# A change to a kernel

A Trainium2 kernel in raw Bass. Each change is traced through the code before it is run; then its result is given, and at the end why.

## The inputs

From the reference program:

~~~python
kernel_name = 'mk_prb_d1_jaxref_r8_0222c1'
~~~

The reference program's inputs, by name, type and shape:

~~~text
L0_attn_q_input: float32 [4, 512, 256]
L0_attn_Wq: float32 [256, 256]
L0_attn_bq: float32 [256]
L0_attn_Wk: float32 [16, 256]
L0_attn_bk: float32 [16]
L0_attn_Wv: float32 [16, 256]
L0_attn_bv: float32 [16]
L0_attn_Wo: float32 [256, 256]
L0_attn_bo: float32 [256]
L0_ffn_w_router: float32 [256, 32]
L0_ffn_corr_bias: float32 [32]
L0_ffn_gate_w: float32 [32, 256, 176]
L0_ffn_up_w: float32 [32, 256, 176]
L0_ffn_down_w: float32 [32, 176, 256]
L0_ffn_sh_gate_w: float32 [256, 352]
L0_ffn_sh_up_w: float32 [256, 352]
L0_ffn_sh_down_w: float32 [352, 256]
~~~

## The kernel

This version passes the check below. Parts that the changes do not touch are left out, as marked.

~~~python
from contextlib import ExitStack
import numpy as np
import concourse.bass as bass
from concourse import mybir
F32 = mybir.dt.float32
BF16 = mybir.dt.bfloat16
F16 = mybir.dt.float16
U32 = mybir.dt.uint32
I32 = mybir.dt.int32
ALU = mybir.AluOpType
ACT = mybir.ActivationFunctionType
AX = mybir.AxisListType.X
P = 128
B, T, D = 4, 512, 256
NTOK = B * T
# ... lines 16 to 24 stand in the diff
VRK = K0 + HD
LAST = 2
NPB = 3
# ... lines 28 to 35 stand in the diff
ROUNDS = NSLOT // RS
assert NSLOT % RS == 0
TOKEN = D + E
ROW = TOKEN + 4
HUGE = 3e38
BIG = 1e30
EPS = 1e-5
SCALE = 0.25
ST_GROUP = 4
NG = NH // ST_GROUP
NPX = 4
NXN = 8
NY = 6
# ... lines 49 to 53 left out
SH = ((0, P), (P, P), (2 * P, 2 * M - 2 * P))
DIES = ((18, 21), (21, 25), (25, 27), (27, 30), (30, 31), (31, 32))
NPAD = 4
EARLY_ROUTING, EARLY_CLEARS = 10, 18
CLEARED = (NSLOT + NPAD - 1) // NPAD
COPIED = 4
ZEROED = NTOK // (NPAD * P)
INITS = COPIED + SUB * 2 + 2 * (SUB - 1) * ZEROED + IT
NIX = 2
NCP = 2
# ... lines 64 to 66 left out
class Once:
    def __init__(self, eng):
        self.eng, self.top = eng, {}
    def wait_ge(self, sem, value):
        if value > self.top.get(id(sem), 0):
            self.top[id(sem)] = value
            self.eng.wait_ge(sem, value)
class Chain:
    def __init__(self, sem):
        self.sem, self.n = sem, 0
    def mark(self, ins):
        ins.then_inc(self.sem, 1)
        self.n += 1
        return self.n
class Plan:
    def __init__(self):
        self.steps, self.nth, self.kinds = [], {}, {}
        self.used, self.last_of = {}, [None] * 8
        self.count = [0] * 9
        self.before = {}
# ... lines 87 to 90 left out
    def bank(self, key, *banks, speaker=None):
        self.before[key] = [u for u in dict.fromkeys(self.last_of[k] for k in banks) if u]
        speaker = banks[0] if speaker is None else speaker
        self.count[speaker] += 1
        self.used[key] = (speaker, self.count[speaker])
        for k in banks:
            self.last_of[k] = self.used[key]
# ... lines 98 to 128 left out
def attend_steps(streams):
    out, late, due = [], None, []
    for b in range(B):
# ... lines 132 to 139 left out
        for g in range(NG):
            for j in range(IT):
# ... lines 142 to 148 left out
                if late is not None:
                    out.append(("PV", *late))
                    if late[2] == IT - 1:
                        due = [[("heads", *late[:2])], []]
                        if late[1] == NG - 1:
                            due += [[("attT", late[0], 0)], [("attT", late[0], 1)]]
                filler()
                late = (b, g, j)
            if b + 2 < B:
                out.append(("stack", b + 2, g))
        assert done == [len(s) for _, _, s in streams[b]], (b, done)
    return out + [("PV", *late)]
def slots_of(j, n):
    return range(RS * j + 2 * n, RS * j + 2 * n + 2) if 0 <= j < ROUNDS else ()
def pairs_of(j):
    return range(2 * j, 2 * j + 2) if 0 <= j < ROUNDS else ()
def make_plan():
    steps = [("stats", 0), ("stats", 1), ("norm", 0), ("rows_act", 0), ("stats", 2), ("norm", 1), ("rows_act", 1),
             ("stats", 3)]
    first = [(0, KC), (0, 0), (0, 1)]
    steps += [("proj1", *u) for u in first] + [("norm", 2), ("norm", 3), ("rows", 2), ("rows", 3), ("stats", 4), ("stats", 5)]
    steps += [("proj2", *u) for u in first] + [("gate", 0, 0), ("up", 0, 0), ("norm", 4), ("rows", 4), ("stats", 6)]
    steps += [("proj3", *u) for u in first] + [("stack", 0, 0), ("gate", 0, 1), ("up", 0, 1), ("norm", 5), ("rows", 5)]
    steps += [("stats", 7), ("norm", 6), ("rows", 6), ("norm", 7), ("rows", 7), ("gated", 0, 0), ("gated", 0, 1), ("masks",)]
# ... lines 173 to 187 left out
    streams = [
        [(0, 36, max_steps(1) + [("clamp", 1)]), (37, 38, [("mrows", 1)]), (39, 40, [("max_out", 1)]), (1, 42, routing[EARLY_ROUTING:]),
         (2, 36, merged(merged(clears[EARLY_CLEARS:], [("copy", n) for n in range(COPIED)]),
                        [("zero", n) for n in range(2 * ZEROED)]))],
        [(0, 36, max_steps(2) + [("clamp", 2)]), (37, 38, [("mrows", 2)]), (39, 40, [("max_out", 2)]), (14, 46, [("down", 0, i) for i in range(IT)]),
         (3, 48, sends[:third]), (8, 48, load_steps(0, DIES[0][0]))],
        [(0, 36, max_steps(3) + [("clamp", 3)]), (37, 38, [("mrows", 3)]), (39, 40, [("max_out", 3)]), (14, 40, [("down", 1, i) for i in range(IT)]),
         (0, 48, sends[third:2 * third]), (43, 44, load_steps(*DIES[0]))],
        [(14, 26, [("down", 2, i) for i in range(IT)]), (0, 28, sends[2 * third:]), (1, 2, load_steps(*DIES[1])),
         (14, 15, load_steps(*DIES[2])), (27, 28, load_steps(*DIES[3])), (35, 36, load_steps(*DIES[4])),
         (16, 17, [("spread",)]), (20, 21, [("experts",)]), (38, 39, [("first_rows",)]), (46, 47, load_steps(*DIES[5]))],
    ]
    steps += attend_steps(streams)
    steps += [("sa", 0), ("heads", B - 1, NG - 1), ("sa", 1), *[("sb", i) for i in range(RS)],
              ("attT", B - 1, 0), ("attT", B - 1, 1)]
    plan = Plan()
    scores = maxes = singles = firsts = 0
    for kind, *a in steps:
        plan.add(kind, *a)
        if kind == "norm":
            for t in (2 * a[0], 2 * a[0] + 1):
                plan.bank(("norm", t), t % (4 if t < 8 else 2))
        elif kind in ("proj1", "values", "gate", "up"):
            plan.bank(("proj" if kind == "proj1" else kind, *a), 4 + firsts % 4)
            firsts += 1
        elif kind == "maxu" and a[0] == 0:
            plan.bank(("maxu", *a), 2 * (maxes % 2), 2 * (maxes % 2) + 1)
            maxes += 1
        elif kind in ("sa", "sb"):
            plan.bank((kind, *a), 2 * (kind == "sb") + a[0] % 2)
        elif kind in ("maxu", "down", "attT", "totals", "ranks", "experts"):
            plan.bank((kind, *a), S_BANKS[singles % 2])
            singles += 1
        elif kind in ("mrows", "heads"):
            plan.bank((kind, *a), X_BANK)
        elif kind == "S":
            plan.bank(("S", *a), 2 * (scores % 2), 2 * (scores % 2) + 1)
            scores += 1
        elif kind == "PV" and a[2] == 0:
            plan.bank(("O", a[0], a[1]), O_BANK, speaker=HEADS_SUM)
    for j in range(ROUNDS + 1):
        for n in range(2):
# ... lines 230 to 236 stand in the diff
            plan.bank(("sc", p), 4 + p % 2)
    for n in range(IT // 2):
        plan.bank(("tail", n), n)
    return plan
def build(nc, x, first, proj, tables, shared, sdn, wts, out):
    plan = make_plan()
    nth, used, before = plan.nth, plan.used, plan.before
    with ExitStack() as ctx:
        def sb(name, shape, dt=F32):
            return ctx.enter_context(nc.sbuf_tensor(name, shape, dt))
        def sbv(name, shape, dt=F32):
            return sb(name, shape, dt)[tuple(slice(None) for _ in shape)]
        def sem(name):
            return ctx.enter_context(nc.semaphore(name))
        def sems(name, n):
            return [sem(f"{name}{i}") for i in range(n)]
        weights = sb("weights", [P, E * WCOL])
        top = [E * WCOL - 37288]
        def carve(shape, dt=F32, parts=P):
            n = int(np.prod(shape))
            words = (n * mybir.dt.size(dt) + 31) // 32 * 8
            v = weights[0:parts, top[0]:top[0] + words]
# ... lines 259 to 266 left out
        def parted(whole, shapes):
            at, views = 0, []
            for shape in shapes:
                n = int(np.prod(shape))
                v = whole[:, at:at + n]
                views.append(v.rearrange("p (a b) -> p a b", b=shape[-1]) if len(shape) > 1 else v)
                at += n
            assert at == whole.shape[1]
            return views
        xnT = sb("xnT", [P, KC, NTOK])
        attT = sb("attT", [P, KC, NTOK])
        first_sb = sb("first_sb", [P, P + 8 + SUB + 1 + E])
        id_sb, col_sb, sub_sb, part_sb, iota_sb = parted(first_sb, ((P,), (8,), (SUB,), (1,), (E,)))
        ecol = sbv("ecol", [P, SUB])
        shared_sb = sb("shared_sb", [P, D + KC * D + KC * 4 * M])
        bo_sb, wo_sb, sgu_sb = parted(shared_sb, ((D,), (KC, D), (KC, 4 * M)))
        last_hidden = sbv("last_hidden", [P, len(SH), T])
        first_k = sbv("first_k", [P, T], BF16)
# ... lines 285 to 288 left out
        v_sb = sbv("v_sb", [P, NT, 2 * HD])
# ... lines 290 to 293 left out
        erow = slot_rows[0:1, 0:SUB * P].bitcast(I32).rearrange("p (q s) -> p q s", q=SUB)
        eid = slot_rows[:, SUB * P:SUB * P + NSLOT]
# ... lines 296 to 305 left out
        pexp_first = [carve([2, T]) for _ in range(NPX)]
# ... lines 307 to 334 left out
        ecmp = carve([SUB, E])
        ntile_raw = carve([2, E])
        assert top[0] >= DIES[0][0] * WCOL
        dies = []
        def until(start, *key):
            dies.append((start, top[0], key))
# ... lines 341 to 344 left out
        until(start, "down", 1, IT - 1)
# ... lines 346 to 349 left out
        ks = [first_k, carve([T], BF16), carve([T], BF16)]
        xn = carve([NXN, D])
        until(start, "attT", 2, 1)
        start = top[0]
        hidden += [carve([len(SH), T]), last_hidden]
        until(start, "down", 2, IT - 1)
# ... lines 356 to 359 left out
        assert top[0] == E * WCOL
        early_rows = attT[:, 0, 0:2 * T].rearrange("p (a b) -> p a b", a=2)
        o_sb = [xn[:, 0:4, :].rearrange("p (a b) d -> p a (b d)", a=2)] * (B - 1) + [early_rows]
        att = [xn[:, 4:8, :]] * (B - 1) + [attT[:, 1, 0:2 * T].rearrange("p (a b) -> p a b", a=IT)]
        sgu_flat = sgu_sb.rearrange("p a b -> p (a b)")
        ores = [sgu_flat[:, i * D:(i + 1) * D] for i in range(NOB)]
        pexp_later = [xnT[:, :, i * T:(i + 1) * T] for i in range(NPX)]
        slot_at = [0]
        xflat = xnT[:, :, :].rearrange("p a b -> p (a b)")
        def slot_view(n):
            v = xflat[:, slot_at[0]:slot_at[0] + n]
            slot_at[0] += n
            return v
# ... lines 373 to 387 stand in the diff
        k_d = nc.dram_tensor("k_d", [B, 3, HD, T], BF16).ap()
        xg_d = nc.dram_tensor("xg_d", [CLEARED * NPAD * P, ROW], F32).ap()
        acc_d = [nc.dram_tensor(f"acc_d{i}", [SUB * FULL, D], F32).ap() for i in range(2)]
        x_v = x.rearrange("(t p) d -> p t d", p=P)
        filled, emptied = sems("filled", 8), sems("emptied", 9)
        x_in = sems("x_in", len(X_CUTS))
        first_in, proj_in, tables_in, shared_in, sdn_in = [
            sem(n) for n in ("first_in", "proj_in", "tables_in", "shared_in", "sdn_in")]
        row_out, qk_out, max_in = sems("row_out", 4), sems("qk_out", NPB), sems("max_in", 2)
        stacked = [sems(f"stacked{b}_", NG) for b in range(B)]
        comb_out, init_in, cleared = sem("comb_out"), sem("init_in"), sem("cleared")
# ... lines 399 to 405 stand in the diff
        stats_done, rstd_done, norm_done, values_done = sem("stats_done"), sem("rstd_done"), sem("norm_done"), sem("values_done")
        high_done, mid_done = sem("high_done"), sem("mid_done")
        rest_done = {"dve": sem("rest_dve"), "pool": sem("rest_pool")}
        low_done = {"dve": sem("low_dve"), "pool": sem("low_pool")}
        clamp_done, mpart_done, pv_done = sem("clamp_done"), sem("mpart_done"), sem("pv_done")
        pairs_ready, gtop_done, masked_ready, mtop_done, selb_ready, comb_ready = [
            sem(n) for n in ("pairs_ready", "gtop_done", "masked_ready", "mtop_done", "selb_ready", "comb_ready")]
        ntile_done, below_ready, below_done, ends_ready, offs_ready = [
            sem(n) for n in ("ntile_done", "below_ready", "below_done", "ends_ready", "offs_ready")]
        slot_experts_done, spread_ready, places_ready, places_done, tokens_ready = [
            sem(n) for n in ("slot_experts_done", "spread_ready", "places_ready", "places_done", "tokens_ready")]
        pad_ready, sigmoid_done, silu_done = [sem(n) for n in ("pad_ready", "sigmoid_done", "silu_done")]
        proj_units = [s[1:] for s in plan.steps if s[0] == "proj1"]
        score_units = [s[1:] for s in plan.steps if s[0] == "S"]
# ... lines 420 to 435 left out
        def piece(h):
            return slice(h * NT * D // PIECES, (h + 1) * NT * D // PIECES)
        def part_of(a, q):
            n = SUB * a + q
            return weights[:, n * NT * D:(n + 1) * NT * D]
        def tokens_of(rows, h, n=1):
            b, t = TAIL_ORDER[h // 2], h % 2 * IT // 2
            return rows[b * T:(b + 1) * T, :].rearrange("(p t) d -> p (t d)", t=IT)[:, t * D:(t + n * IT // 2) * D]
        def load_parts(eng, w, q):
            for a in (1, 0):
                last = max(i for i in range(NSLOT) if acc_of(i) == a)
                w.wait_ge(added[last % NY], 16 * (last // NY + 1))
                k, n = used["sd", NSLOT - 1]
# ... lines 449 to 452 left out
        def sync_program(eng):
# ... lines 454 to 456 left out
            def rows(g):
# ... lines 458 to 468 left out
            def stack(b, g):
                heads = slice(0, NH)
# ... lines 471 to 473 left out
                if b >= 2:
                    heads = slice(g * ST_GROUP, (g + 1) * ST_GROUP)
# ... lines 476 to 494 left out
            def load(n):
                if n == 0:
                    for i in range(NPB):
                        w.wait_ge(qk_out[i], 16 * len(proj_units) // NPB)
                    k, m = used["up", B - 1, len(SH) - 1]
# ... lines 500 to 504 left out
                    w.wait_ge(init_in, 16 * INITS)
                    w.wait_ge(cleared, 16 * CLEARED)
                for start, end, key in dies:
                    if start < (n + 1) * WCOL and end > n * WCOL:
                        k, m = used[key]
                        w.wait_ge(filled[k], m)
                cols = slice(n * WCOL, (n + 1) * WCOL)
                eng.dma_start(weights[:, cols], wts[:, cols]).then_inc(loaded, 16)
            def store(b, i):
                k, n = used["down", b, i]
# ... lines 515 to 517 left out
            def load_rows(j):
# ... lines 519 to 521 left out
                elif j == 1:
                    w.wait_ge(pv_done, B * NG * IT)
                else:
# ... lines 525 to 527 left out
                    w.wait_ge(weight_done, j - 1)
                eng.dma_start(xg[j % 2], xg_d[RS * j * P:RS * (j + 1) * P, :].rearrange("(s p) c -> p s c", p=P)
                              ).then_inc(gathered[j % 2], 16)
            for kind, *a in plan.steps:
                if kind == "rows":
                    rows(*a)
# ... lines 534 to 539 left out
                elif kind == "copy":
                    r = slice(a[0] * NTOK // COPIED, (a[0] + 1) * NTOK // COPIED)
                    eng.dma_start(acc_d[1][r, :], x[r, :]).then_inc(init_in, 16)
                    if a[0] < 2:
                        for q in range(SUB):
                            eng.dma_start(acc_d[a[0]][q * FULL + NTOK:(q + 1) * FULL, :],
                                          pad_sb[:, 0, 0:D]).then_inc(init_in, 16)
                    t = (B - 1) * IT + a[0]
                    w.wait_ge(shared_in, 16)
                    eng.dma_start(acc_d[0][t * P:(t + 1) * P, :], bo_sb).then_inc(init_in, 16)
                elif kind == "zero":
                    at = FULL + a[0] // 2 * NPAD * P
                    eng.dma_start(acc_d[a[0] % 2][at:at + NPAD * P, :].rearrange("(p i) c -> p i c", i=NPAD),
                                  pad_sb[:, :, 0:D]).then_inc(init_in, 16)
# ... lines 554 to 561 left out
                elif kind == "down":
                    store(*a)
                elif kind == "first_rows":
# ... lines 565 to 572 left out
        def scalar_program(eng):
# ... lines 574 to 576 left out
            load_const(first_sb[:, :], first, first_in)
            load_const(proj_sb, proj, proj_in)
            def turned_tokens(g):
                for t in (2 * g, 2 * g + 1):
                    k, n = used["norm", t]
                    w.wait_ge(filled[k], n)
                    eng.copy(xnT[:, :, t * P:(t + 1) * P],
                             bank[:, k, 0:D].rearrange("p (a b) -> p a b", a=KC)).then_inc(emptied[k], 1)
            def rows(g):
# ... lines 586 to 589 left out
            def split_high(b, c):
# ... lines 591 to 603 left out
                else:
# ... lines 605 to 608 left out
                    eng.copy(vr_sb[0:HD + E, b % 2, :], bank[0:HD + E, k, :]).then_inc(emptied[k], 1)
                w.wait_ge(emptied[k], n)
                w.wait_ge(qk_out[i], 16 * (u // NPB))
                eng.copy(parts_sb[r:r + m, i, 0, :], q3).then_inc(high_done, 1)
            def split_mid(b, c):
# ... lines 614 to 616 left out
                eng.copy(parts_sb[r:r + m, i, 1, :], q32[r:r + m, i, :]).then_inc(mid_done, 1)
            def logits(b):
# ... lines 619 to 622 left out
                eng.copy(scores[:, b * IT:(b + 1) * IT, :], vr[:, :, HD:HD + E]).then_inc(emptied[k], 1)
            def sigmoids():
                k, n = used["values", B - 1]
# ... lines 626 to 639 left out
            def head_rows(b, g):
                at = b * NG + g
                if at >= 2:
                    k2, n2 = used["heads", (at - 2) // NG, (at - 2) % NG]
                    w.wait_ge(filled[k2], n2)
                w.wait_ge(pv_done, nth["PV", b, g, IT - 1])
                eng.copy(o_sb[b][:, g % 2, :], bank[:, O_BANK, :]).then_inc(emptied[HEADS_SUM], 1)
            def turned_heads(b, half):
                k, n = used["attT", b, half]
                w.wait_ge(filled[k], n)
                eng.copy(attT[:, :, b * T + half * 2 * P:b * T + (half + 1) * 2 * P].rearrange("p c (i t) -> p i c t", t=P),
# ... lines 651 to 665 left out
            def pair_turned(p):
# ... lines 667 to 671 left out
                eng.copy(xgT[p % 2], bank[:, k, :].rearrange("p (s a b) -> p s a b", s=2, a=KC)).then_inc(emptied[k], 1)
            def slot_silu(i):
                k, n = used["sb", i]
                if i >= 2:
                    k2, n2 = used["sb", i - 2]
                    w.wait_ge(emptied[k2], n2)
                w.wait_ge(filled[k], n)
                eng.activation(sg[i % 2], bank[:, k, 0:M], ACT.Silu).then_inc(silu_done, 1)
# ... lines 680 to 696 stand in the diff
                    if a[0] == 0:
                        load_const(shared_sb[:, :], shared, shared_in)
                    elif a[0] == 1:
                        load_const(tables_sb, tables, tables_in)
                        load_const(sdn_sb[:, :, :], sdn, sdn_in)
                elif kind == "rows_act":
                    rows(*a)
                elif kind == "proj1":
# ... lines 705 to 707 left out
                elif kind == "masks":
                    w.wait_ge(tables_in, 16)
                    eng.copy(mask_sb, masks32).then_inc(mask_ready, 1)
# ... lines 711 to 720 left out
                elif kind == "attT":
# ... lines 722 to 725 left out
                    max_rows(*a)
                elif kind == "sa":
                    pair_turned(*a)
                elif kind == "sb":
                    slot_silu(*a)
            for j in range(ROUNDS + 1):
                for n in range(2):
                    for i in slots_of(j, n) if j else ():
# ... lines 734 to 739 stand in the diff
                    pair_turned_hidden(p)
            load_parts(eng, w, 1)
        def vector_program(eng):
            w, own = Once(eng), Chain(dve_step)
            for i in range(3):
                eng.memset(ks[i][96:128, :], 1.0).then_inc(dve_ready, 1)
            own.mark(eng.memset(pad_flat, 0.0))
            def constants_ready():
# ... lines 748 to 763 left out
            def normalize(g):
                for t in (2 * g, 2 * g + 1):
# ... lines 766 to 771 left out
                    eng.tensor_scalar(xn[:, t % NXN, :], xin[:, t, :], mv[:, t, 0:1], rstd[:, t:t + 1],
                                      ALU.subtract, ALU.mult).then_inc(norm_done, 1)
# ... lines 774 to 785 left out
            def values(b):
# ... lines 787 to 790 left out
                eng.tensor_tensor(v_sb[:, b * IT:(b + 1) * IT, 0:HD], vr[:, :, 0:HD],
# ... lines 792 to 802 left out
            def clamp(b):
                k, n = used[max_steps(b)[-1]]
                w.wait_ge(emptied[k], n)
                eng.tensor_scalar(mx[:, b % 2], mx[:, b % 2], -BIG / 10, -1.0, ALU.max, ALU.mult).then_inc(clamp_done, 1)
            def max_parts(b):
                k, n = used["mrows", b]
                i, rows = b % 2, NH * IT
                w.wait_ge(filled[k], n)
                eng.tensor_copy(mrow[0:rows, 0, :], bank[0:rows, k, 0:P]).then_inc(emptied[k], 1)
# ... lines 812 to 814 left out
                own.mark(eng.tensor_copy(mpart[0:rows, i, 0, :], mrow[0:rows, 0, :]))
                w.wait_ge(dve_step, own.n)
                own.mark(eng.tensor_tensor(mrow[0:rows, 1, :], mrow[0:rows, 0, :], mpart[0:rows, i, 0, :], ALU.subtract))
                w.wait_ge(dve_step, own.n)
                own.mark(eng.tensor_copy(mpart[0:rows, i, 1, :], mrow[0:rows, 1, :]))
                w.wait_ge(dve_step, own.n)
                eng.tensor_tensor(mpart[0:rows, i, 2, :], mrow[0:rows, 1, :], mpart[0:rows, i, 1, :],
                                  ALU.subtract).then_inc(mpart_done, 1)
            def heads(b, g):
# ... lines 824 to 830 left out
                if 0 < b < B - 1:
                    k2, n2 = used["attT", b - 1, 1]
                    w.wait_ge(filled[k2], n2)
                w.wait_ge(dve_step, own.n)
                eng.tensor_tensor(att[b][:, :, g * 64:g * 64 + 64].rearrange("p i (h c) -> p i h c", h=ST_GROUP),
                                  o4[:, :, :, 0:HD], lrec[:, s].unsqueeze(3).to_broadcast([P, IT, ST_GROUP, HD]),
                                  ALU.mult).then_inc(emptied[k], 1)
# ... lines 838 to 849 left out
            def ranks():
# ... lines 851 to 855 left out
                own.mark(eng.tensor_scalar(ntile_raw[:, 0], cnt, (SR - 1) / 2, 1.0 / SR, ALU.add, ALU.mult))
# ... lines 857 to 860 left out
            def slot_experts():
                w.wait_ge(ends_ready, 1)
                w.wait_ge(first_in, 16)
                for q in range(SUB):
# ... lines 865 to 867 left out
                own.mark(eng.tensor_reduce(ecol[:, 0:SUB], ecmp, AX, ALU.add))
                w.wait_ge(dve_step, own.n)
                eng.tensor_scalar(ecol[:, 0:SUB], ecol[:, 0:SUB], float(E - 1), None, ALU.min).then_inc(slot_experts_done, 1)
            def spread_experts():
                w.wait_ge(slot_experts_done, 1)
                eng.tensor_copy(spread.rearrange("p (q r) -> p q r", q=SUB),
                                ecol[:, 0:SUB].unsqueeze(2).to_broadcast([P, SUB, SR])).then_inc(spread_ready, 1)
            def expert_numbers():
                k, n = used["experts",]
                w.wait_ge(filled[k], n)
                eng.tensor_copy(erow, bank[0:1, k, 0:SUB * P].rearrange("p (q s) -> p q s", q=SUB))
                eng.tensor_copy(eid, bank[:, k, SUB * P:SUB * P + NSLOT]).then_inc(emptied[k], 1)
            def places(n):
                k6 = slice(0, TOPK)
# ... lines 882 to 889 left out
            def gated(b, c):
# ... lines 891 to 894 left out
                eng.tensor_tensor(hidden[b][0:m, c, :], sh_act[0:m, u % 2, :], bank[0:m, k2, :],
                                  ALU.mult).then_inc(emptied[k2], 1)
            def with_bias(b, i):
                k, n = used["down", b, i]
                t = b * IT + i
                w.wait_ge(stored[t % NOB], 16 * (t // NOB))
                w.wait_ge(shared_in, 16)
                w.wait_ge(filled[k], n)
                eng.tensor_tensor(ores[t % NOB], bank[:, k, 0:D], bo_sb, ALU.add).then_inc(emptied[k], 1)
            def slot_gated(i):
                k, n = used["sb", i]
                if i >= RS:
# ... lines 907 to 913 stand in the diff
                    w.wait_ge(added[i % NY], 16 * (i // NY + 1))
                eng.tensor_scalar(index[:, j % NIX, :], xg[j % 2][:, :, TOKEN].bitcast(U32), part_sb, None, ALU.add)
                own.mark(eng.tensor_tensor(weight[:, j % NIX, :, 0:E], iota_sb.unsqueeze(1).to_broadcast([P, RS, E]),
                                           eid[:, RS * j:RS * (j + 1)].unsqueeze(2).to_broadcast([P, RS, E]), ALU.is_equal))
                w.wait_ge(dve_step, own.n)
                own.mark(eng.tensor_tensor(weight[:, j % NIX, :, 0:E], weight[:, j % NIX, :, 0:E],
                                           xg[j % 2][:, :, D:TOKEN], ALU.mult))
                w.wait_ge(dve_step, own.n)
                eng.tensor_reduce(weight[:, j % NIX, :, E], weight[:, j % NIX, :, 0:E], AX, ALU.add).then_inc(weight_done, 1)
            second = {}
            def second_gate_up(i):
                if i == 0:
                    k2, n2 = used["experts",]
                    w.wait_ge(emptied[k2], n2)
                    k2, n2 = used["down", B - 2, IT - 1]
                    w.wait_ge(filled[k2], n2)
                    for t in range((B - 1) * IT):
                        w.wait_ge(stored[t % NOB], 16 * (t // NOB + 1))
                    w.wait_ge(loaded, 16 * E)
                second[i] = eng.value_load(erow[0:1, 1, i:i + 1]) & (E - 1)
                if i >= NCP:
                    k, n = used["sb", i - NCP]
                    w.wait_ge(filled[k], n)
                eng.tensor_copy(second_gu[i % NCP], weights[:, bass.ds(second[i] * WCOL, GU)].rearrange(
                    "p (a b) -> p a b", a=KC)).then_inc(second_gu_done, 1)
            def second_down(i):
                if i == 1:
                    k, n = used["attT", B - 1, 1]
                    w.wait_ge(filled[k], n)
# ... lines 943 to 949 stand in the diff
                    statistics(*a)
                elif kind == "norm":
                    normalize(*a)
                elif kind == "proj2" and sub_by[tuple(a)] == "dve":
                    split_rest(*a)
                elif kind == "proj3" and sub_by[tuple(a)] == "dve":
                    split_low(*a)
# ... lines 957 to 988 left out
                elif kind == "experts":
# ... lines 990 to 995 left out
                elif kind == "down":
# ... lines 997 to 1002 left out
            for j in range(ROUNDS + 1):
                for n in range(2):
                    for i in slots_of(j, n) if j else ():
# ... lines 1006 to 1008 left out
                    for i in slots_of(j - 1, 1) if n == 0 else ():
# ... lines 1010 to 1012 left out
                for i in slots_of(j, 0):
                    second_down(i)
            def add_parts(a, h):
                w.wait_ge(part_in[a * PIECES + h // (a + 1) * (a + 1)], 16 * SUB)
                return eng.tensor_tensor(part_of(a, 0)[:, piece(h)], part_of(a, 0)[:, piece(h)], part_of(a, 1)[:, piece(h)], ALU.add)
            for h in range(PIECES):
                own.mark(add_parts(1, h))
                if TAIL_ORDER[h // 2] == B - 1:
# ... lines 1021 to 1029 left out
        def gpsimd_program(eng):
            w, own = Once(eng), Chain(pool_step)
            eng.memset(half_neg, -0.5).then_inc(pool_ready, 1)
            for v, value in ((v_sb, 1.0), (sfc, HUGE), (masked, HUGE), (gsum, HUGE), (comb_flat, 0.0)):
                eng.memset(v, value).then_inc(pool_ready, 1)
            def deviations(g):
                ts = slice(2 * g, 2 * g + 2)
# ... lines 1037 to 1060 left out
            def group_mask():
# ... lines 1062 to 1064 left out
                own.mark(eng.tensor_scalar(gsel[:, :, 0:G], gsel[:, :, 0:G], -1.0, BIG, ALU.add, ALU.mult))
# ... lines 1066 to 1068 left out
            def combine():
# ... lines 1070 to 1073 left out
                eng.tensor_tensor(comb[:, :, 0:E], sel, scores, ALU.mult).then_inc(comb_ready, 1)
            def offsets():
                w.wait_ge(ntile_done, 1)
                eng.tensor_tensor(cmp_a, ltri_sb, ntile.unsqueeze(1).to_broadcast([P, E, E]), ALU.mult).then_inc(below_ready, 1)
                w.wait_ge(below_done, 1)
                eng.tensor_tensor(ends, offs, ntile, ALU.add).then_inc(ends_ready, 1)
                eng.tensor_scalar(offs, offs, float(SR), 1.0, ALU.mult, ALU.add).then_inc(offs_ready, 1)
            def places():
# ... lines 1082 to 1086 left out
                eng.tensor_tensor(pos, pos, sel, ALU.mult).then_inc(places_ready, 1)
# ... lines 1088 to 1097 left out
            for kind, *a in plan.steps:
                if kind == "stats":
                    if a[0] == 1:
                        deviations(0)
                        w.wait_ge(proj_in, 16)
                        eng.tensor_scalar(bq_sb, bq_sb, SCALE, None, ALU.mult).then_inc(bias_ready, 1)
# ... lines 1104 to 1123 left out
            def add(i):
                a, y = acc_of(i), i % NY
                k, n = used["sd", i]
                if i < 2:
                    w.wait_ge(init_in, 16 * INITS)
# ... lines 1129 to 1132 left out
                if j is not None:
                    w.wait_ge(added[j % NY], 16 * (j // NY + 1))
                w.wait_ge(emptied[k], n)
                eng.indirect_dma_start(
                    out=acc_d[a][:, :], out_offset=bass.IndirectOffsetOnAxis(ap=index[:, i // RS % NIX, i % RS:i % RS + 1], axis=0),
                    in_=ys[y], in_offset=None, compute_op=ALU.add).then_inc(added[y], 16)
            for i in range(NSLOT):
                add(i)
        def tensor_program(eng):
# ... lines 1142 to 1152 left out
            def project(b, c):
                k, n = used["proj", b, c]
                rows, r0 = (P, 0) if c < KC else (HD, K0)
# ... lines 1156 to 1176 left out
            def scores_by_row(b, i, h0, nh, pair):
                key = ("maxu", b, i, h0, nh, pair)
# ... lines 1179 to 1194 left out
            def turn_max(b):
# ... lines 1196 to 1199 left out
                eng.transpose(bank[0:NH * IT, k, 0:P], mx[:, b % 2].rearrange("p h i -> p (h i)"),
                              id_sb).then_inc(filled[k], 1)
            def scores_by_key(b, g, j, half):
# ... lines 1203 to 1209 left out
                for p in range(2):
                    for m in range(per):
                        h = g * ST_GROUP + heads[p * per + m]
                        eng.matmul(bank[:, k + p, m * wide:(m + 1) * wide], ks[b % 3][0:99, c0:c0 + P],
                                   qs[b % 2][0:99, h, c0:T], start=True, stop=True, skip_group_check=True)
                        ins = eng.matmul(bank[:, k + p, m * wide:m * wide + P], mask_sb[:, 0, :], mask_sb[:, 2, :],
                                         start=False, stop=True, skip_group_check=True)
                ins.then_inc(filled[k], 1)
            def weigh_values(b, g, j):
# ... lines 1219 to 1223 left out
                for h in range(ST_GROUP):
# ... lines 1225 to 1227 left out
                    at = heads.index(h)
                    w.wait_ge(emptied[k2], n2)
                    ins = eng.matmul(bank[32 * h:32 * h + 32, O_BANK, c0:T], v_sb[:, b * IT + j, :],
                                     pexp_of(b, px_of[b, g, j, half])[:, at // per, at % per * wide:(at % per + 1) * wide],
                                     start=(j == 0), stop=True, skip_group_check=True)
                ins.then_inc(pv_done, 1)
            def turn_heads(b, g):
# ... lines 1235 to 1239 left out
                for i in range(IT):
                    ins = eng.transpose(bank[:, k, i * P:(i + 1) * P], o_sb[b][:, g % 2, i * P:(i + 1) * P], id_sb)
                ins.then_inc(filled[k], 1)
            def turn_attention(b, half):
                k, n = used["attT", b, half]
                for k2, n2 in before["attT", b, half]:
# ... lines 1246 to 1248 left out
                for i in range(2 * half, 2 * half + 2):
                    for c in range(KC):
                        ins = eng.transpose(bank[:, k, ((i % 2) * KC + c) * P:((i % 2) * KC + c + 1) * P],
                                            att[b][:, i, c * P:(c + 1) * P], id_sb)
# ... lines 1253 to 1259 left out
            def ranks():
# ... lines 1261 to 1263 left out
                eng.matmul(bank[:, k, :], mask_sb[:, 3, :], selb2, start=True, stop=True, skip_group_check=True)
                for t in range(NT - 1):
                    m = NT - 1 - t
                    ins = eng.matmul(bank[:, k, (t + 1) * E:].rearrange("p (t e) -> p t e", e=E), mask_sb[:, 4, :],
                                     selb[:, t, :].unsqueeze(1).to_broadcast([P, m, E]), start=False, stop=True,
                                     skip_group_check=True)
                ins.then_inc(filled[k], 1)
            def expert_row():
                k, n = used["experts",]
                for k2, n2 in before["experts",]:
                    w.wait_ge(emptied[k2], n2)
                w.wait_ge(spread_ready, 1)
                for q in range(SUB):
                    eng.matmul(bank[0:1, k, q * P:(q + 1) * P], ecol[:, q:q + 1], id_sb, start=True, stop=True)
                eng.transpose(bank[:, k, SUB * P:(SUB + 1) * P], spread, id_sb).then_inc(filled[k], 1)
            def gate_up(half, b, c):
                at, m = SH[c]
                at += 2 * M if half == "up" else 0
# ... lines 1282 to 1285 left out
                for i in range(KC):
                    ins = eng.matmul(bank[0:m, k, :], sgu_sb[:, i, at:at + m], xnT[:, i, b * T:(b + 1) * T],
                                     start=(i == 0), stop=(i == KC - 1))
                ins.then_inc(filled[k], 1)
            def shared_rows(b, tokens, out_rows, first):
                for c, (_, m) in enumerate(SH):
                    k2, n2 = used["up", b, c]
                    w.wait_ge(emptied[k2], n2)
                    eng.matmul(out_rows, hidden[b][0:m, c, tokens], sdn_sb[0:m, c, :],
                               start=first and c == 0, stop=False, skip_group_check=True)
            def attended_rows(b, tokens, out_rows):
                k2, n2 = used["attT", b, 1]
                w.wait_ge(emptied[k2], n2)
                for c in range(KC):
                    ins = eng.matmul(out_rows, attT[:, c, b * T:(b + 1) * T][:, tokens], wo_sb[:, c, :],
                                     start=False, stop=(c == KC - 1), skip_group_check=True)
                return ins
            def down(b, i):
                k, n = used["down", b, i]
                for k2, n2 in before["down", b, i]:
                    w.wait_ge(emptied[k2], n2)
                w.wait_ge(sdn_in, 16)
                tokens = slice(i * P, (i + 1) * P)
                shared_rows(b, tokens, bank[:, k, 0:D], True)
                attended_rows(b, tokens, bank[:, k, 0:D]).then_inc(filled[k], 1)
            def last_down(n):
# ... lines 1312 to 1314 left out
                for i in range(2):
                    tokens = slice(2 * n + i, T, IT)
                    shared_rows(B - 1, tokens, bank[:, k, i * D:(i + 1) * D], i == 0)
                    ins = attended_rows(B - 1, tokens, bank[:, k, i * D:(i + 1) * D])
                ins.then_inc(filled[k], 1)
            def pair_turn(p):
# ... lines 1321 to 1325 left out
                for m in range(2):
                    for c in range(KC):
                        ins = eng.transpose(bank[:, k, (KC * m + c) * P:(KC * m + c + 1) * P],
                                            xg[j % 2][:, 2 * p % RS + m, c * P:(c + 1) * P], id_sb)
                ins.then_inc(filled[k], 1)
            expert = {}
            def slot_gate_up(i):
                k, n = used["sb", i]
                if i == 0:
                    k2, n2 = used["experts",]
                    w.wait_ge(emptied[k2], n2)
                    w.wait_ge(loaded, 16 * E)
                expert[i] = eng.value_load(erow[0:1, 0, i:i + 1]) & (E - 1)
# ... lines 1339 to 1342 left out
                w.wait_ge(second_gu_done, i + 1)
                rows = xgT[i // 2 % 2][:, i % 2]
                for c in range(KC):
                    eng.matmul(bank[0:SR, k, 0:2 * M], rows[:, c, 0:SR],
                               weights[:, bass.ds(expert[i] * WCOL + c * 2 * M, 2 * M)],
                               start=(c == 0), stop=(c == KC - 1), skip_group_check=True)
                    ins = eng.matmul(bank[SR:P, k, 0:2 * M], rows[:, c, SR:P], second_gu[i % NCP][:, c, :],
                                     start=(c == 0), stop=(c == KC - 1), skip_group_check=True)
                ins.then_inc(filled[k], 1)
            def pair_turn_hidden(p):
# ... lines 1353 to 1382 stand in the diff
                elif kind == "proj1":
                    project(*a)
                elif kind == "values":
                    turn_values(*a)
                elif kind == "maxu":
                    scores_by_row(*a)
                elif kind == "mrows":
# ... lines 1390 to 1396 left out
                elif kind == "attT":
# ... lines 1398 to 1402 left out
                elif kind == "experts":
# ... lines 1404 to 1406 left out
                elif kind == "down":
                    down(*a)
                elif kind == "sa":
                    pair_turn(*a)
                elif kind == "sb":
                    slot_gate_up(*a)
            for j in range(ROUNDS + 1):
# ... lines 1414 to 1421 stand in the diff
                    pair_turn_hidden(p)
            for n in range(IT // 2):
                last_down(n)
        block = ctx.enter_context(nc.Block())
        block.sync(sync_program)
        block.scalar(scalar_program)
        block.vector(vector_program)
        block.gpsimd(gpsimd_program)
        block.tensor(tensor_program)
def chunked(a, k):
    return np.ascontiguousarray(a.reshape(k, a.shape[0] // k, -1).transpose(1, 0, 2))
def side_by_side(*parts):
    return np.concatenate([p.reshape(P, -1) for p in parts], 1)
def constants():
    p = np.arange(P)
    ident = np.eye(P, dtype=np.float32)
    masks = np.ones((P, 5, P), np.float32)
    masks[:, 0] = np.eye(P)
    masks[:, 1] = np.where(p[None, :] < p[:, None], 0.0, -BIG)
    masks[:, 2] = masks[:, 1].T
    masks[:, 3] = p[:, None] < p[None, :]
    jc = np.broadcast_to(np.arange(NT, dtype=np.float32) * P, (P, E, NT))
    ltri = np.broadcast_to((np.arange(E)[None, :] < np.arange(E)[:, None]).astype(np.float32), (P, E, E))
    col = np.zeros((P, 8), np.float32)
    col[:, 0] = p
    col[:, 4:8] = NTOK + (4 * p[:, None] + np.arange(NPAD)) % P
    subs = SUB * p[:, None] + np.arange(SUB)
    part = p // SR * FULL
    iota = np.broadcast_to(np.arange(E), (P, E))
    col = side_by_side(col, subs, part, iota).astype(np.float32)
    return dict(ident=ident, masks=masks, jc=jc, ltri=ltri, col=col)
def kernel(**inputs):
    import concourse.bacc as bacc
    from concourse.bass_utils import run_bass_kernel_spmd
    a = {k.removeprefix("L0_").removeprefix("attn_").removeprefix("ffn_"): np.asarray(v) for k, v in inputs.items()}
# ... lines 1457 to 1464 stand in the diff
        x=a["q_input"].reshape(NTOK, D),
        first=side_by_side(c["ident"], c["col"]),
        proj=side_by_side(chunked(a["Wq"].reshape(NH, HD, D).transpose(1, 0, 2).reshape(D, D).T, KC),
                          chunked(np.concatenate([a["Wv"].T, a["w_router"],
                                                  np.zeros((D, K0 - HD - E), np.float32), a["Wk"].T], 1), KC),
                          a["bq"].reshape(NH, HD).T.reshape(KC, P).T,
                          np.tile(a["bk"], P // HD), rows(a["bv"]), rows(a["corr_bias"])),
        tables=side_by_side(c["jc"], c["ltri"], c["masks"]),
        shared=side_by_side(rows(a["bo"]), chunked(a["Wo"].T, KC),
                            chunked(np.concatenate([a["sh_gate_w"], a["sh_up_w"]], 1), KC)),
        sdn=chunked(np.concatenate([a["sh_down_w"], np.zeros((len(SH) * P - 2 * M, D), np.float32)], 0), len(SH)), wts=wts)
    arrays = {f"in_{k}": np.ascontiguousarray(v) for k, v in arrays.items()}
    nc = bacc.Bacc("TRN2", target_bir_lowering=False, num_devices=1, dynamic_dma_scratch_size=8192)
    args = [nc.dram_tensor(k, v.shape, mybir.dt.from_np(v.dtype), kind="ExternalInput").ap()
# ... lines 1479 to 1482 left out
    return r.results[0]["out_y"].reshape(B, T, D)
~~~

## The check

Each version is built for the chip and then run in the instruction-level simulator with its race detector on. The run must end, and the outputs must be finite and agree with the reference within bounds. A version can fail by a data race, a semaphore race, a deadlock, NaN or inf, wrong values, a read of memory that it has not written, or a refusal by the build. The simulator fills memory that was never written with NaN and refuses most reads of bytes that still belong to an earlier tile.

## Change 1, to the kernel above

~~~diff
--- before.py
+++ after.py
@@ -16,9 +16,11 @@
 NT = NTOK // P
 IT = T // P
 KC = D // P
+SUB = 2
+SR = P // SUB
 NH, HD = 16, 16
 E, M = 32, 176
-MC = M // 2
+MR = M - P
 G, GE = 8, 4
 TOPK = 6
 K0 = 64
@@ -28,8 +30,6 @@
 NOB = 5
 WCOL = KC * 2 * M + 2 * D
 GU = KC * 2 * M
-SUB = 2
-SR = P // SUB
 NSLOT = ((NTOK * TOPK) // SR + E - 1 + SUB - 1) // SUB
 FULL = NTOK + P
 RS = 4
@@ -230,7 +230,7 @@
             for i in slots_of(j, n) if j else ():
                 plan.bank(("sb", i), 2 + i % 2)
             for i in slots_of(j - 1, n):
-                plan.bank(("sd", i), 6 + i // 2 % 2)
+                plan.bank(("sd", i), 6 + i % 2)
         for p in pairs_of(j + 1):
             plan.bank(("sa", p), p % 2)
         for p in pairs_of(j):
@@ -373,15 +373,16 @@
         xg = [stage, slot_view(RS * ROW).rearrange("p (a b) -> p a b", a=RS)]
         xgT = [slot_view(2 * D).rearrange("p (s a b) -> p s a b", s=2, a=KC) for _ in range(2)]
         sg = [slot_view(M) for _ in range(2)]
-        hh = [slot_view(M) for _ in range(RS)]
-        hT = [v.rearrange("p (s a b) -> p s a b", s=2, a=2) for v in (slot_view(4 * P), v_sb.rearrange("p a b -> p (a b)"))]
+        hh = [slot_view(3 * P) for _ in range(RS // 2)]
+        hT = [v.rearrange("p (a b) -> p a b", a=3) for v in (slot_view(3 * P), v_sb.rearrange("p a b -> p (a b)")[:, 0:3 * P])]
         index = slot_view(NIX * RS).bitcast(U32).rearrange("p (a b) -> p a b", a=NIX)
         weight = slot_view(NIX * RS * (E + 1)).rearrange("p (a b c) -> p a b c", a=NIX, b=RS)
         assert slot_at[0] <= KC * NTOK
         rows_of_two = [(c, D * i) for c in range(KC) for i in range(IT)]
         ys = [attT[:, c, at:at + D] for c, at in rows_of_two[:NY]]
         second_gu = [attT[:, :, 2 * T:2 * T + 2 * M], sgu_flat[:, 0:GU].rearrange("p (a b) -> p a b", a=KC)]
-        second_dn = [sgu_flat[0:MC, GU:GU + 2 * D], attT[0:MC, 1, 2 * D:4 * D]]
+        first_rest = [attT[i % 2 * SR:i % 2 * SR + MR, c, at:at + D] for c, at in rows_of_two[NY:] for i in range(2)]
+        second_dn = [sgu_flat[:, GU:GU + 2 * D], attT[:, 1, 2 * D:4 * D]]
         bank = ctx.enter_context(nc.psum_tensor("bank", [P, 8, 512], F32))
         rows_d = nc.dram_tensor("rows_d", [NTOK, ROW], F32).ap()
         q_d = nc.dram_tensor("q_d", [B, 3, D, T], BF16).ap()
@@ -399,7 +400,8 @@
         loaded, stored, gathered, added = sem("loaded"), sems("stored", NOB), sems("gathered", 2), sems("added", NY)
         part_in = sems("part_in", 2 * PIECES)
         fetched, sent = sems("fetched", NST), sems("sent", NST)
-        second_gu_done, second_dn_done, weight_done = sem("second_gu_done"), sem("second_dn_done"), sem("weight_done")
+        second_gu_done, second_dn_done, first_done, weight_done = [
+            sem(n) for n in ("second_gu_done", "second_dn_done", "first_done", "weight_done")]
         merged_done, out_done = sem("merged_done"), sem("out_done")
         dve_step, act_step, pool_step = sem("dve_step"), sem("act_step"), sem("pool_step")
         pool_ready, dve_ready, mask_ready, bias_ready = sem("pool_ready"), sem("dve_ready"), sem("mask_ready"), sem("bias_ready")
@@ -680,17 +682,31 @@
             def pair_turned_hidden(p):
                 k, n = used["sc", p]
                 if p >= 2:
-                    k2, n2 = used["sd", 2 * (p - 2) + 1]
-                    w.wait_ge(filled[k2], n2)
-                w.wait_ge(filled[k], n)
-                eng.copy(hT[p % 2][0:MC], bank[0:MC, k, :].rearrange("p (s a b) -> p s a b", s=2, a=2)).then_inc(emptied[k], 1)
+                    for i in (2 * p - 4, 2 * p - 3):
+                        k2, n2 = used["sd", i]
+                        w.wait_ge(filled[k2], n2)
+                w.wait_ge(filled[k], n)
+                eng.copy(hT[p % 2], bank[:, k, 0:3 * P].rearrange("p (a b) -> p a b", a=3)).then_inc(emptied[k], 1)
             def slot_scaled(i):
                 k, n = used["sd", i]
                 w.wait_ge(added[i % NY], 16 * (i // NY))
                 w.wait_ge(weight_done, i // RS + 1)
-                w.wait_ge(filled[k], used["sd", i | 1][1])
-                eng.activation(ys[i % NY], bank[:, k, i % 2 * D:(i % 2 + 1) * D], ACT.Copy,
+                w.wait_ge(filled[k], n)
+                eng.activation(ys[i % NY], bank[:, k, 0:D], ACT.Copy,
                                scale=weight[:, i // RS % NIX, i % RS, E:]).then_inc(emptied[k], 1)
+            def first_rows(i):
+                if i == 0:
+                    k, n = used["attT", B - 1, 1]
+                    w.wait_ge(emptied[k], n)
+                    k, n = used["experts",]
+                    w.wait_ge(emptied[k], n)
+                    w.wait_ge(loaded, 16 * E)
+                if i >= RS:
+                    k, n = used["sd", i - RS]
+                    w.wait_ge(filled[k], n)
+                first = eng.value_load(erow[0:1, 0, i:i + 1]) & (E - 1)
+                rows = slice(i % 2 * SR, i % 2 * SR + MR)
+                eng.copy(first_rest[i % RS], weights[rows, bass.ds(first * WCOL + GU + D, D)]).then_inc(first_done, 1)
             for kind, *a in plan.steps:
                 if kind == "norm":
                     turned_tokens(*a)
@@ -734,6 +750,8 @@
                         slot_silu(i)
                     for i in slots_of(j - 1, n):
                         slot_scaled(i)
+                    for i in slots_of(j, n):
+                        first_rows(i)
                 for p in pairs_of(j + 1):
                     pair_turned(p)
                 for p in pairs_of(j):
@@ -907,7 +925,10 @@
                     k2, n2 = used["sc", (i - RS) // 2]
                     w.wait_ge(filled[k2], n2)
                 w.wait_ge(silu_done, i + 1)
-                eng.tensor_tensor(hh[i % RS], sg[i % 2], bank[:, k, M:2 * M], ALU.mult).then_inc(emptied[k], 1)
+                tile, s = hh[i // 2 % 2], i % 2
+                eng.tensor_tensor(tile[:, s * P:(s + 1) * P], sg[s][:, 0:P], bank[:, k, M:M + P], ALU.mult)
+                eng.tensor_tensor(tile[:, 2 * P + s * SR:2 * P + s * SR + MR], sg[s][:, P:M], bank[:, k, M + P:2 * M],
+                                  ALU.mult).then_inc(emptied[k], 1)
             def round_weights(j):
                 w.wait_ge(gathered[j % 2], 16 * (j // 2 + 1))
                 for i in range(RS * (j - NIX), RS * (j - NIX + 1)) if j >= NIX else ():
@@ -943,7 +964,7 @@
                 if i >= NCP:
                     k, n = used["sd", i - NCP]
                     w.wait_ge(filled[k], n)
-                eng.tensor_copy(second_dn[i % NCP], weights[0:MC, bass.ds(second[i] * WCOL + GU, 2 * D)]
+                eng.tensor_copy(second_dn[i % NCP], weights[:, bass.ds(second[i] * WCOL + GU, 2 * D)]
                                 ).then_inc(second_dn_done, 1)
             for kind, *a in plan.steps:
                 if kind == "stats":
@@ -1353,30 +1374,33 @@
                 k, n = used["sc", p]
                 for k2, n2 in before["sc", p]:
                     w.wait_ge(emptied[k2], n2)
-                for m in range(2):
-                    i = 2 * p + m
+                for i in (2 * p, 2 * p + 1):
                     k2, n2 = used["sb", i]
                     w.wait_ge(emptied[k2], n2)
-                    for c in range(2):
-                        ins = eng.transpose(bank[0:MC, k, (2 * m + c) * P:(2 * m + c + 1) * P],
-                                            hh[i % RS][:, c * MC:(c + 1) * MC], id_sb)
+                for c in range(3):
+                    ins = eng.transpose(bank[:, k, c * P:(c + 1) * P], hh[p % 2][:, c * P:(c + 1) * P], id_sb)
                 ins.then_inc(filled[k], 1)
-            def slot_down(i):
-                k, n = used["sd", i]
-                if i % 2 == 0:
+            def pair_down(p):
+                k, n = used["sc", p]
+                w.wait_ge(emptied[k], n)
+                turned = hT[p % 2]
+                for i in (2 * p, 2 * p + 1):
+                    k, n = used["sd", i]
                     for k2, n2 in before["sd", i]:
                         w.wait_ge(emptied[k2], n2)
-                k2, n2 = used["sc", i // 2]
-                w.wait_ge(emptied[k2], n2)
-                w.wait_ge(second_dn_done, i + 1)
-                rows, at = hT[i // 2 % 2][0:MC, i % 2], i % 2 * D
-                for c in range(2):
-                    eng.matmul(bank[0:SR, k, at:at + D], rows[:, c, 0:SR],
-                               weights[0:MC, bass.ds(expert[i] * WCOL + GU + c * D, D)],
-                               start=(c == 0), stop=(c == 1), skip_group_check=True)
-                    ins = eng.matmul(bank[SR:P, k, at:at + D], rows[:, c, SR:P], second_dn[i % NCP][:, c * D:(c + 1) * D],
-                                     start=(c == 0), stop=(c == 1), skip_group_check=True)
-                ins.then_inc(filled[k], 1)
+                    w.wait_ge(second_dn_done, i + 1)
+                    eng.matmul(bank[0:SR, k, 0:D], turned[:, i % 2, 0:SR], weights[:, bass.ds(expert[i] * WCOL + GU, D)],
+                               start=True, stop=False, skip_group_check=True)
+                    eng.matmul(bank[SR:P, k, 0:D], turned[:, i % 2, SR:P], second_dn[i % NCP][:, 0:D],
+                               start=True, stop=False, skip_group_check=True)
+                w.wait_ge(first_done, 2 * p + 2)
+                for i in (2 * p, 2 * p + 1):
+                    k, n = used["sd", i]
+                    rest = slice(i % 2 * SR, i % 2 * SR + MR)
+                    eng.matmul(bank[0:SR, k, 0:D], turned[rest, 2, 0:SR], first_rest[i % RS],
+                               start=False, stop=True, skip_group_check=True)
+                    eng.matmul(bank[SR:P, k, 0:D], turned[rest, 2, SR:P], second_dn[i % NCP][rest, D:2 * D],
+                               start=False, stop=True, skip_group_check=True).then_inc(filled[k], 1)
             for kind, *a in plan.steps:
                 if kind == "norm":
                     turn_tokens(*a)
@@ -1414,8 +1438,8 @@
                 for n in range(2):
                     for i in slots_of(j, n) if j else ():
                         slot_gate_up(i)
-                    for i in slots_of(j - 1, n):
-                        slot_down(i)
+                    if j:
+                        pair_down(2 * j - 2 + n)
                 for p in pairs_of(j + 1):
                     pair_turn(p)
                 for p in pairs_of(j):
@@ -1457,8 +1481,10 @@
     def rows(v):
         return np.broadcast_to(v, (P, v.shape[0]))
     gu = np.stack([a["gate_w"], a["up_w"]], 2).reshape(E, KC, P, 2 * M).transpose(2, 0, 1, 3).reshape(P, E, GU)
-    dn = a["down_w"].reshape(E, 2, MC, D).transpose(2, 0, 1, 3).reshape(MC, E, 2 * D)
-    dn = np.concatenate([dn, np.zeros((P - MC, E, 2 * D), dn.dtype)], 0)
+    dn = np.zeros((P, E, 2 * D), gu.dtype)
+    dn[:, :, 0:D] = a["down_w"][:, 0:P].transpose(1, 0, 2)
+    for r in range(0, P, SR):
+        dn[r:r + MR, :, D:] = a["down_w"][:, P:].transpose(1, 0, 2)
     wts = np.concatenate([gu, dn], 2).reshape(P, E * WCOL)
     c = constants()
     arrays = dict(
~~~

### Trace

1. The diff, in order.
 - Constants: `MC` (88) goes and `MR = M - P` = 48 arrives. `SUB` and `SR` (64) move up.
 - Plan: "sd" banks change from `6 + i // 2 % 2` to `6 + i % 2`.
 - Views: `hh` becomes two tiles of 384 words and `hT` becomes [P, 3, P] twice. `first_rest` is new, in `attT`. `second_dn` widens to 128 partitions.
 - Semaphores: `first_done` is new.
 - ScalarE: hT copy, `slot_scaled`, new `first_rows`.
 - VectorE: `slot_gated` writes two pieces, and `second_down` copies all partitions.
 - TensorE: three transposes per pair; `pair_down` replaces `slot_down`.
 - Host: `dn` is repacked as rows 0..127 plus 48 rest rows repeated at 0 and 64.

2. Constants and space. NSLOT = (192+31+1)//2 = 112 and ROUNDS = 28. The slot views take 1168 (xg) + 1024 (xgT) + 352 (sg) + 768 (hh) + 384 (hT) + 8 + 264 = 3968 words, and `assert slot_at[0] <= KC * NTOK` allows 4096. WCOL = 704 + 512 = 1216, as before, and host `dn` still has 2D columns.

3. Banks and counts for "sd". Slot 0 takes bank 6, slot 1 bank 7, slot 2 bank 6. Each slot has one `filled[k]` increment (last matmul of `pair_down`) and one `emptied[k]` increment (`slot_scaled`), which matches one `plan.bank` call. `before["sd", i]` is slot i-2 for later slots, and `pair_down` waits on it for both slots. The counts agree.

4. Does accumulation survive? For slot 0, `bank[0:SR, 6]` and `bank[SR:P, 6]` are started in separate quadrants (0-1 and 2-3). The Trainium skill's PSUM page says a first matmul clears the bits of its bank on the quadrants it writes, so neither clears the other. Slot 1 uses bank 7. The rest matmuls read rows 0..47 for even slots into bank 6 and rows 64..111 for odd slots into bank 7, so the two half-height row tiles never share a bank. Both operands start at the same partition, 0 or 64. This holds.

5. Are the gap columns of `hh` written? Columns 256+48..256+63 and 256+112..256+127 are not written by `slot_gated` but are transposed. `hh` lies in `xnT`, which `turned_tokens` fills for all 16 tiles and the exps into `pexp_later` then overwrite, so the bytes are written and likely finite. They land in turned rows 48..63 and 112..127, outside `rest`. They do no harm. `hT[1]` lies in `v_sb`, memset to 1.0 and read only by PV matmuls earlier on the same queue.

6. Reuse of `hh` and `hT`. Slot 4 writes `hh[0]` after `used["sc", (4-4)//2]`, pair 0's transposes. Pair 2 writes `hT[0]` after slots 0 and 1 have filled "sd". Both are closed by those waits.

7. `first_rows` on ScalarE. For i=0 it waits for `emptied` of ("attT", 3, 1), for `emptied` of "experts" (incremented by the eid copy behind erow's copy) and for `loaded` 16*E, so the index and the weights are present. At i=4 it waits for slot 0's "sd". The local `first` shadows the parameter inside that function only, so `load_const(first_sb[:, :], first, first_in)` is unaffected.

8. Where is `first_rest`? `rows_of_two` lists (c, 256*i), c outer, i in 0..3: (0,0), (0,256), (0,512), (0,768), (1,0), (1,256), (1,512), (1,768). With NY = 6, `ys` takes the first six. `rows_of_two[6:]` is (1,512) and (1,768). Thus:
 - first_rest[0] = attT[0:48, 1, 512:768]
 - first_rest[1] = attT[64:112, 1, 512:768]
 - first_rest[2] = attT[0:48, 1, 768:1024]
 - first_rest[3] = attT[64:112, 1, 768:1024]

 Does anything else live there? `second_dn[1]` is `attT[:, 1, 2 * D:4 * D]` = attT[:, 1, 512:1024], all 128 partitions. It contains all four `first_rest` views. `second_gu[0]` is attT[:, :, 1024:1376] and does not overlap.

9. Does a wait separate the two uses? In round 0, ScalarE runs `first_rows(0)` and writes attT[0:48, 1, 512:768]. VectorE's `second_down(1)` copies slot 1's second expert into attT[:, 1, 512:1024]. Its waits are `filled` of ("attT", 3, 1) when i == 1 and, only for i >= NCP, "sd" of i-2. Neither concerns `first_done`. ScalarE waits for `emptied` of attT, "experts" and `loaded`, none of them `second_dn_done`. The only printed waiter on `first_done` is TensorE in `pair_down`. The two writes are unordered.

10. Could some hidden order rescue it? Pair 0 needs both contents at once. `pair_down(0)` reads `second_dn[1][:, 0:D]` on all partitions for slot 1 and then `first_rest[0]`, rows 0..47 of the same columns, for slot 0. Whichever write comes last spoils the other operand. Moreover `first_rows(2)` and `(3)` write columns 768:1024, where slot 1's rest product reads `second_dn[1][64:112, D:2D]`; they wait for no "sd" since i < RS, so first_rows(3) also races `second_down(1)`'s write of what TensorE reads there. A middle trip repeats it: `second_down(3)` waits only for slot 1 and `first_rows(4)` only for slot 0. The last pair, slots 110 and 111, uses first_rest[2], first_rest[3] and second_dn[1], again shared.

11. Remaining places. Round order: ScalarE does scaled slots of j-1, then first rows of j; `pair_down(2j-2+n)` needs first rows of round j-1, already issued. VectorE's copy for slot 4 waits for slot 2's "sd", which needs only copies 0..3. No cycle appears. The ScalarE copy moves 48 partitions from start 0 or 64 to the same start, an ordinary SBUF access.

12. Weighing. The double use of attT[:, 1, 512:1024] is present on every schedule, with unordered writes by two engines and unordered write against read. Wrong values would also follow, but the race detector should meet the unordered accesses first. Nothing printed suggests a build refusal or a deadlock before that. The forecast is a data race in SBUF.

Verdict before the run: it fails with a data race (chance of passing: 3 in 100).

### Result

The version failed with a data race.

~~~text
RaceCondition: Single-core race (core 0)
WRITE(attT) without proper synchronization with prior op WRITE(attT) which is DVE instruction #435, but this WRITE is only synchronized with DVE instructions through #423.
Prior Instruction I-4257 : DVE TensorCopy out=[dt.float32@attT_set+2560:[[4096, 128], [1, 512]]] in=[dt.float32@weights_set:R[DVE_tmp_4262][[38912, 128], [1, 512]]]  update:S[second_dn_done]++1
Current Instruction I-1003 : ACT TensorCopy out=[dt.float32@attT_set+2560:[[4096, 48], [1, 256]]] in=[dt.float32@weights_set:R[Activation_tmp_1012][[38912, 48], [1, 256]]]  update:S[first_done]++1
~~~

## Trying a fix

Steps 8 to 10 found this fault. I-4257 is VectorE's copy into `second_dn[1]`, at attT word 2560; I-1003 is ScalarE's 48-partition copy into `first_rest[0]` at the same word. The views need separate homes, since one pair reads both; a wait would not help.

~~~diff
--- before.py
+++ after.py
@@ -380,8 +380,8 @@
         assert slot_at[0] <= KC * NTOK
         rows_of_two = [(c, D * i) for c in range(KC) for i in range(IT)]
-        ys = [attT[:, c, at:at + D] for c, at in rows_of_two[:NY]]
-        second_gu = [attT[:, :, 2 * T:2 * T + 2 * M], sgu_flat[:, 0:GU].rearrange("p (a b) -> p a b", a=KC)]
-        first_rest = [attT[i % 2 * SR:i % 2 * SR + MR, c, at:at + D] for c, at in rows_of_two[NY:] for i in range(2)]
-        second_dn = [sgu_flat[:, GU:GU + 2 * D], attT[:, 1, 2 * D:4 * D]]
+        ys = [attT[:, 0, i * D:(i + 1) * D] for i in range(NY)]
+        second_gu = [sgu_flat[:, i * GU:(i + 1) * GU].rearrange("p (a b) -> p a b", a=KC) for i in range(NCP)]
+        first_rest = [attT[i % 2 * SR:i % 2 * SR + MR, c, at:at + D] for c, at in rows_of_two[IT:IT + 2] for i in range(2)]
+        second_dn = [attT[:, 1, 4 * D:6 * D], attT[:, 1, 2 * D:4 * D]]
         bank = ctx.enter_context(nc.psum_tensor("bank", [P, 8, 512], F32))
         rows_d = nc.dram_tensor("rows_d", [NTOK, ROW], F32).ap()
~~~

The views become disjoint: `ys` takes attT plane 0 columns 0:1536, `first_rest` plane 1 columns 0:512, `second_dn` plane 1 columns 512:1536, and `second_gu` exactly the 1408 words of `sgu_flat`. Columns from 1536 stay with the last batch. `second_gate_up(0)` already waits for the last reads of batch 2 and the stores from `ores`, which also covers `second_dn[0]`. The remaining risk is a left-out user of the moved ranges or a later fault in the new matmuls; a pass is likely. Chance of passing: 82 in 100.

The patched version passed the check.

The pass shows in the simulator that `first_rest`, `second_dn`, `ys` and `second_gu` can stand in these disjoint ranges beside the other users of `attT` and `sgu_flat`, left-out lines included; no hunk ran alone, and the patched version was not run on a chip. The patch cures the fault by placement, adds no wait, and keeps the whole change. It gives up the spare words: `sgu_flat` and plane 1 below column 1536 are full. The forecast relies on `second_gate_up(0)` running before `second_down(0)`, which `second[i]` requires. No further place to mend shows.

## Why change 1 failed

The deciding rule comes from the message and the Trainium skill's overview, which calls unsynced access to one memory a real hazard.

Before the change, the printed ScalarE writes to `attT` after the last attention turn were those of `ys`, outside the columns of `second_dn[1]`. VectorE alone filled `second_dn[1]`, and its wait on the "sd" of i - NCP guarded reuse.

A chip can be harmed: if the DVE copy lands after ACT's and before TensorE reads `first_rest[0]`, the rest product of slot 0 reads rows 0..47 of slot 1's second expert in place of rows 128..175 of its own first expert (not run).

The trace in hindsight. The forecast was right. Steps 8 and 9 decided it: the overlap and the missing wait are the message's pair.
 - Step 10, "Whichever write comes last spoils the other operand", holds in pair 0. `pair_down` reads `second_dn[i % NCP][:, 0:D]` before `w.wait_ge(first_done, 2 * p + 2)`, but behind its wait for `emptied` of "sc", which ScalarE's hT copy raises after `first_rows(0)`, so the ACT write of `first_rest[0]` lands before that read. In pair 1 the sentence holds too: `first_rest[3]` and `second_dn[1][64:112, D:2 * D]` are the same bytes, and slot 3 reads both after the waits for both writes, so one product gets the other's rows whenever the slot's two experts differ.
 - Step 11, "which needs only copies 0..3", is false: slot 2's `filled` also needs `first_done` at 4. For the same reason step 9's "Neither concerns `first_done`" is false for i >= NCP, since the "sd" of i-2 fills only after a wait on `first_done`; slot 1 has no such wait, so its race stands.
 - Step 11's "No cycle appears" and step 5's "read only by PV matmuls" rest partly on left-out lines.

Step 10's second race, `first_rows(3)` against `second_down(1)`'s write, is gone from the patched version, where the two views no longer share columns. The stop left accumulation and deadlock untested; the pass clears them in the simulator.

To carry over. When a change adds buffers carved from leftover slices of a shared tensor, expand every view there to columns and partitions, and for each overlap find the waits that order each write against the other view's writes and reads. If both contents are needed at once, no order of the writes helps and the views need separate places. When a view moves, also list the new place's last readers.
